# A change to a kernel

A Trainium2 kernel in Tile for eight cores. Each change is traced through the code before it is run; then its result is given, and at the end why.

## The inputs

From the reference program:

~~~python
kernel_name = 'mk_cond_resid_d2_seqx_r8_08b205'
~~~

The reference program's inputs, by name, type and shape, before any split over the cores:

~~~text
x: bfloat16 [128, 32, 256]
cond_2048: bfloat16 [128, 256]
L0_cond_W_emb: bfloat16 [256, 512]
L0_cond_b_emb: bfloat16 [512]
L0_cond_g_norm: bfloat16 [256]
L0_cond_W_qkv: bfloat16 [256, 768]
L0_cond_g_q: bfloat16 [16]
L0_cond_g_k: bfloat16 [16]
L0_cond_W_out: bfloat16 [256, 256]
L1_cond_W_ih: bfloat16 [256, 768]
L1_cond_W_hh: bfloat16 [256, 768]
L1_cond_b_ih: bfloat16 [768]
L1_cond_b_hh: bfloat16 [768]
~~~

## The kernel

This version passes the check below. Lines that stand in the diff are not repeated here, as marked.

~~~python
import concourse.bass as bass
import concourse.tile as tile
from concourse import mybir
from concourse.masks import make_identity
BF = mybir.dt.bfloat16
F32 = mybir.dt.float32
AF = mybir.ActivationFunctionType
OP = mybir.AluOpType
ET = mybir.EngineType
AX = mybir.AxisListType
def input_shard_spec():
    sh = ("core_a", "core_b", "hbm")
    return {"x": (sh, None, None), "cond_2048": (sh, None)}
def kernel(tc, ins, outs):
    nc = tc.nc
    out = outs[0]
    V_, A_, P_, T_ = nc.vector, nc.scalar, nc.gpsimd, nc.tensor
# ... lines 18 to 25 stand in the diff
        wqkv = sb.tile([128, 2, 768], BF, name="wqkv")
        wout = sb.tile([128, 2, 256], BF, name="wout")
        wih = sb.tile([128, 2, 768], BF, name="wih")
        whh = sb.tile([128, 2, 768], BF, name="whh")
        bemb = sb.tile([1, 512], BF, name="bemb")
        gn = sb.tile([1, 256], BF, name="gn")
        gqk = sb.tile([1, 2, 16], BF, name="gqk")
# ... lines 33 to 316 stand in the diff
~~~

## The check

Each version is built for the chip and then run in the instruction-level simulator with its race detector on. The run must end, and the outputs must be finite and agree with the reference within bounds. A version can fail by a data race, a semaphore race, a deadlock, NaN or inf, wrong values, a read of memory that it has not written, or a refusal by the build. The simulator fills memory that was never written with NaN and refuses most reads of bytes that still belong to an earlier tile. Tile gives a tile its slot at its first write; tiles of one tag take their slots in the order in which the code first writes them, while other ready work may be reordered; a deadlock over slots is found when the kernel is built. The race detector takes semaphore waits and drains, with what follows from them, as order. Queue order serves between TensorE's matmuls and transposes, except in the row-tile case below; on another engine it does not order a compute instruction's write after an earlier compute instruction's read, whatever the distance. It also counts as data races, when nothing orders them, two engines on one PSUM bank and 32-partition quadrant, reads included; two matmuls from different row tiles of one tiling mode into one bank and quadrant; and two Pool instructions in which different Q7 cores both read or both write the same 16 partitions, the cores being counted from each operand's start partition. A wait on an engine's compute instruction covers its earlier compute instructions. Most reads of SBUF or PSUM bytes last written under another tensor's name are refused, padding included.

## Change 1, to the kernel above

~~~diff
--- before.py
+++ after.py
@@ -18,8 +18,9 @@
     def row(ap, n):
         return ap.rearrange("(o n) -> o n", o=1)
     def mm(o, l, r, start, stop=True):
-        T_.matmul(o, lhsT=l, rhs=r, start=start, stop=stop, skip_group_check=True)
-    with tc.sbuf_pool(name="sb", bufs=1) as sb:
+        return T_.matmul(o, lhsT=l, rhs=r, start=start, stop=stop, skip_group_check=True)
+    with tc.sbuf_pool(name="sb", bufs=1) as sb, tc.psum_pool(name="ps", bufs=1) as psp:
+        PS = psp.tile([128, 8, 512], F32, name="PS")
         x_sb = sb.tile([128, 4, 256], BF, name="x_sb")
         cond = sb.tile([16, 256], BF, name="cond")
         wemb = sb.tile([128, 2, 512], BF, name="wemb")
@@ -33,284 +34,363 @@
         bias2 = sb.tile([2, 768], BF, name="bias2")
         xin = ins["x"][:, :, :].rearrange("(g j) t c -> g t j c", j=4)
         for g in range(4):
-            nc.sync.dma_start(out=x_sb[32 * g:32 * g + 32], in_=xin[g])
-        nc.scalar.dma_start(out=cond[:], in_=ins["cond_2048"][:, :])
-        nc.scalar.dma_start(out=wemb[:], in_=ins["L0_cond_W_emb"][:, :].rearrange("(k p) n -> p k n", p=128))
-        nc.scalar.dma_start(out=wqkv[:], in_=ins["L0_cond_W_qkv"][:, :].rearrange("(k p) n -> p k n", p=128))
-        nc.gpsimd.dma_start(out=bemb[:], in_=row(ins["L0_cond_b_emb"][:], 512))
-        nc.gpsimd.dma_start(out=gn[:], in_=row(ins["L0_cond_g_norm"][:], 256))
-        nc.gpsimd.dma_start(out=gqk[:, 0], in_=row(ins["L0_cond_g_q"][:], 16))
-        nc.gpsimd.dma_start(out=gqk[:, 1], in_=row(ins["L0_cond_g_k"][:], 16))
-        nc.sync.dma_start(out=wout[:], in_=ins["L0_cond_W_out"][:, :].rearrange("(k p) n -> p k n", p=128))
-        nc.sync.dma_start(out=wih[:], in_=ins["L1_cond_W_ih"][:, :].rearrange("(k p) n -> p k n", p=128))
-        nc.sync.dma_start(out=whh[:], in_=ins["L1_cond_W_hh"][:, :].rearrange("(k p) n -> p k n", p=128))
-        nc.gpsimd.dma_start(out=bias2[0:1, :], in_=row(ins["L1_cond_b_ih"][:], 768))
-        nc.gpsimd.dma_start(out=bias2[1:2, :], in_=row(ins["L1_cond_b_hh"][:], 768))
+            (nc.sync, nc.scalar)[g % 2].dma_start(out=x_sb[32 * g:32 * g + 32], in_=xin[g])
+        nc.sync.dma_start(out=cond[:], in_=ins["cond_2048"][:, :])
+        nc.sync.dma_start(out=wemb[:], in_=ins["L0_cond_W_emb"][:, :].rearrange("(k p) n -> p k n", p=128))
+        nc.sync.dma_start(out=wqkv[:], in_=ins["L0_cond_W_qkv"][:, :].rearrange("(k p) n -> p k n", p=128))
+        P_.dma_start(out=bemb[:], in_=row(ins["L0_cond_b_emb"][:], 512))
+        P_.dma_start(out=gn[:], in_=row(ins["L0_cond_g_norm"][:], 256))
         ident = sb.tile([128, 128], BF, name="ident")
         make_identity(nc, ident[:])
         mask8 = sb.tile([128, 8], BF, name="mask8")
         P_.memset(mask8[:], 1.0)
         P_.affine_select(out=mask8[:], in_=mask8[:], pattern=[[-16, 8]], compare_op=OP.is_ge, fill=0.0, base=0, channel_multiplier=1)
         P_.affine_select(out=mask8[:], in_=mask8[:], pattern=[[16, 8]], compare_op=OP.is_ge, fill=0.0, base=15, channel_multiplier=-1)
-        ones = sb.tile([128, 256], BF, name="ones")
+        P_.dma_start(out=gqk[:, 0], in_=row(ins["L0_cond_g_q"][:], 16))
+        P_.dma_start(out=gqk[:, 1], in_=row(ins["L0_cond_g_k"][:], 16))
+        nc.sync.dma_start(out=wout[:], in_=ins["L0_cond_W_out"][:, :].rearrange("(k p) n -> p k n", p=128))
+        nc.sync.dma_start(out=wih[:], in_=ins["L1_cond_W_ih"][:, :].rearrange("(k p) n -> p k n", p=128))
+        nc.sync.dma_start(out=whh[:], in_=ins["L1_cond_W_hh"][:, :].rearrange("(k p) n -> p k n", p=128))
+        P_.dma_start(out=bias2[0:1, :], in_=row(ins["L1_cond_b_ih"][:], 768))
+        P_.dma_start(out=bias2[1:2, :], in_=row(ins["L1_cond_b_hh"][:], 768))
+        A_.preload_act_table_set("natural_log_exp_and_others")
+        ones = sb.tile([128, 512], BF, name="ones")
         V_.memset(ones[:], 1.0)
+        eps = sb.tile([128, 1], F32, name="eps")
+        V_.memset(eps[:], 1e-6)
         selc = sb.tile([2, 128, 2], BF, name="selc")
         V_.memset(selc[:], 0.5)
         V_.memset(selc[0:1, :, 0], 0.0)
         V_.memset(selc[0:1, :, 1], 1.0)
-        eps = sb.tile([128, 1], F32, name="eps")
-        V_.memset(eps[:], 1e-6)
-        identh = sb.tile([128, 128], BF, name="identh")
-        V_.tensor_scalar_mul(identh[:], ident[:], 0.5)
         bl = sb.tile([128, 4, 32], BF, name="bl")
         V_.memset(bl[:], 0.0)
-        for i in range(4):
-            V_.tensor_copy(bl[:, i, 8 * i:8 * i + 8], mask8[:])
+        qtm = sb.tile([128, 2, 4, 4, 4, 32], BF, name="qtm")
+        P_.memset(qtm[:], 0.0)
+        trz = sb.tile([128, 32, 2], F32, name="trz")
+        P_.memset(trz[:], 0.0)
+        identh = sb.tile([128, 128], BF, name="identh")
         E32 = sb.tile([32, 4, 128], BF, name="E32")
-        V_.tensor_copy(E32[:].rearrange("p i (h d) -> p (i h) d", d=16), ident[0:32, 0:32].unsqueeze(2).to_broadcast([32, 32, 16]))
-        mask4 = sb.tile([128, 4, 32], BF, name="mask4")
-        V_.tensor_copy(mask4[0:64], mask8[0:64, 0:4].unsqueeze(2).to_broadcast([64, 4, 32]))
-        V_.tensor_copy(mask4[64:128], mask8[64:128, 4:8].unsqueeze(2).to_broadcast([64, 4, 32]))
+        mask2 = sb.tile([128, 2, 32], BF, name="mask2")
         mc = sb.tile([128, 2], F32, name="mc")
-        V_.tensor_reduce(mc[:], mask8[:].rearrange("p (a s) -> p s a", s=2), op=OP.add, axis=AX.X)
         idm = sb.tile([128, 2, 128], BF, name="idm")
         wom = sb.tile([128, 2, 2, 256], BF, name="wom")
-        for s in range(2):
-            V_.tensor_scalar_mul(idm[:, s], ident[:], mc[:, s:s + 1])
-            V_.tensor_scalar_mul(wom[:, s], wout[:], mc[:, s:s + 1])
-        qtm = sb.tile([128, 2, 4, 4, 4, 32], BF, name="qtm")
-        P_.memset(qtm[:], 0.0)
         wa = sb.tile([128, 2, 768], BF, name="wa")
         wb = sb.tile([128, 2, 768], BF, name="wb")
         G = sb.tile([128, 2, 16], BF, name="G")
         SH = sb.tile([128, 2, 16], BF, name="SH")
         condT = sb.tile([128, 2, 16], BF, name="condT")
         kcol = sb.tile([128, 1], F32, name="kcol")
+        cols = sb.tile([128, 4], F32, name="cols")
         S = sb.tile([128, 2, 33, 16], BF, name="S")
         Bm = [sb.tile([128, 2, 16], BF, name=f"Bm{i}") for i in range(2)]
         Am = [sb.tile([128, 2, 16], BF, name=f"Am{i}") for i in range(2)]
-        trz = sb.tile([128, 32, 2], F32, name="trz")
-        P_.memset(trz[:], 0.0)
         tz = [sb.tile([128, 32], F32, name=f"tz{i}") for i in range(2)]
         xm = sb.tile([128, 2, 512], BF, name="xm")
+        xms = sb.tile([128, 2, 512], BF, name="xms")
         vt = sb.tile([128, 4, 256], BF, name="vt")
-        kbd = sb.tile([128, 2, 16, 4, 32], BF, name="kbd")
+        kbd = sb.tile([128, 2, 16, 2, 32], BF, name="kbd")
         x2T = sb.tile([128, 2, 32, 16], BF, name="x2T")
-        with tc.psum_pool(name="psA", bufs=1) as ps, tc.sbuf_pool(name="sbA", bufs=2) as sa:
-            pm = ps.tile([128, 512], F32, name="pm")
-            pm2 = pm[:].bitcast(BF) if False else None
+        kqs = sb.tile([128, 4, 512], BF, name="kqs")
+        sq = [sb.tile([128, 512], BF, name=f"sq{i}") for i in range(4)]
+        kh = [sb.tile([128, 512], BF, name=f"kh{i}") for i in range(2)]
+        lnr = [sb.tile([32, 512], F32, name=f"lnr{i}") for i in range(2)]
+        rT = [sb.tile([32, 512], BF, name=f"rT{i}") for i in range(2)]
+        gqx = sb.tile([1, 2, 8, 16], BF, name="gqx")
+        ssq = sb.tile([128, 4], F32, name="ssq")
+        rr = sb.tile([128, 4], F32, name="rr")
+        junk = [sb.tile([128, 256], BF, name=f"junk{i}") for i in range(4)]
+        dg = [sb.tile([128, 128], BF, name=f"dg{i}") for i in range(4)]
+        every = sb.tile([128, 4, 8, 256], BF, name="every")
+        stage = sb.tile([128, 4, 256], BF, name="stage")
+        pm = PS[:, 0]
+        for k in range(2):
+            mm(pm[:, k * 16:k * 16 + 16], cond[:, k * 128:k * 128 + 128], ident[0:16, 0:16], k == 0)
+        V_.tensor_copy(condT[:], pm[:, 0:32].rearrange("p (k b) -> p k b", k=2))
+        for j in range(4):
+            if j % 2 == 0:
+                A_.activation(junk[j][:], x_sb[:, j], AF.Square, accum_out=ssq[:, j:j + 1])
+            else:
+                V_.scalar_tensor_tensor(junk[j][:], x_sb[:, j], 1.0, x_sb[:, j], OP.mult, OP.mult, accum_out=ssq[:, j:j + 1])
+        A_.activation(rr[:], ssq[:], AF.Ln, scale=1.0 / 256, bias=eps[:])
+        A_.activation(rr[:], rr[:], AF.Exp, scale=-0.5)
+        for m in range(2):
+            mm(pm[:, 128 + m:129 + m], gn[:, m * 128:m * 128 + 128], ones[0:1, 0:1], False)
+        for m in range(4):
+            o = pm[:, 64 + m * 16:80 + m * 16]
+            mm(o, bemb[:, m * 128:m * 128 + 128], ones[0:1, 0:16], False)
             for k in range(2):
-                mm(pm[:, k * 16:k * 16 + 16], cond[:, k * 128:k * 128 + 128], ident[0:16, 0:16], k == 0)
-            A_.copy(condT[:], pm[:, 0:32].rearrange("p (k b) -> p k b", k=2))
-            for m in range(4):
-                o = pm[:, 64 + m * 16:80 + m * 16]
-                mm(o, bemb[:, m * 128:m * 128 + 128], ones[0:1, 0:16], False)
+                mm(o, wemb[:, k, m * 128:m * 128 + 128], condT[:, k], False)
+        V_.tensor_copy(cols[:, 0:2], pm[:, 128:130])
+        V_.scalar_tensor_tensor(G[:], pm[:, 64:96].rearrange("p (m b) -> p m b", m=2), 1.0, cols[:, 0:2].unsqueeze(2).to_broadcast([128, 2, 16]), OP.add, OP.mult)
+        V_.tensor_copy(SH[:], pm[:, 96:128].rearrange("p (m b) -> p m b", m=2))
+        bc = lambda a: a.rearrange("p (g j) -> p j g", j=4).unsqueeze(3).to_broadcast([128, 4, 4, 32])
+        tok = lambda a: a.rearrange("p (j g t) -> p j g t", j=4, g=4)
+        for j in range(4):
+            V_.tensor_scalar_mul(dg[j][:], ident[:], rr[:, j:j + 1])
+            for k in range(2):
+                mm(PS[:, 1 + k, j * 128:j * 128 + 128], x_sb[:, j, k * 128:k * 128 + 128], dg[j][:], j == 0)
+        pkq = lambda i: PS[:, 3 + i]
+        for i in range(4):
+            c0 = (256 if i < 2 else 0) + (i % 2) * 128
+            for k in range(2):
+                mm(tok(pkq(i)), wqkv[:, k, c0:c0 + 128], bc(SH[:, k]), k == 0)
+        for k in range(2):
+            V_.tensor_tensor(tok(xm[:, k]), tok(PS[:, 1 + k]), bc(G[:, k]), OP.mult)
+            P_.tensor_tensor(tok(xms[:, k]), tok(xm[:, k]), bc(SH[:, k]), OP.add)
+        for i in range(4):
+            V_.tensor_copy(bl[:, i, 8 * i:8 * i + 8], mask8[:])
+        V_.tensor_copy(E32[:].rearrange("p i (h d) -> p (i h) d", d=16), ident[0:32, 0:32].unsqueeze(2).to_broadcast([32, 32, 16]))
+        V_.tensor_reduce(mc[:], mask8[:].rearrange("p (a s) -> p s a", s=2), op=OP.add, axis=AX.X)
+        V_.tensor_copy(mask2[:], mc[:].unsqueeze(2).to_broadcast([128, 2, 32]))
+        for i in range(4):
+            c0 = (256 if i < 2 else 0) + (i % 2) * 128
+            for k in range(2):
+                mm(pkq(i), wqkv[:, k, c0:c0 + 128], xm[:, k], False)
+        ssb = [PS[:, 7], PS[:, 0]]
+        rbb = [PS[:, 1], PS[:, 7], PS[:, 2], PS[:, 3]]
+        for w in range(2):
+            for i in (2 * w, 2 * w + 1):
+                if w == 0:
+                    A_.copy(kqs[:, i], pkq(i))
+                else:
+                    V_.tensor_copy(kqs[:, i], pkq(i))
+                V_.tensor_tensor(sq[i][:], kqs[:, i], kqs[:, i], OP.mult)
+                mm(ssb[w][0:32, :], bl[:, i], sq[i][:], i % 2 == 0)
+            A_.activation(lnr[w][:], ssb[w][0:32, :], AF.Ln, scale=1.0 / 16, bias=eps[0:32])
+            A_.activation(rT[w][:], lnr[w][:], AF.Exp, scale=-0.5)
+        V_.tensor_copy(gqx[:], gqk[:].unsqueeze(2).to_broadcast([1, 2, 8, 16]))
+        for s in range(2):
+            mm(PS[:, 2, s:s + 1], gqx[:, s].rearrange("o h d -> o (h d)"), ones[0:1, 0:1], s == 0)
+        V_.tensor_copy(cols[:, 2:4], PS[:, 2, 0:2])
+        V_.scalar_tensor_tensor(kcol[:], cols[:, 2:3], 0.25, cols[:, 3:4], OP.mult, OP.mult)
+        for i in range(2):
+            mm(rbb[i], E32[:, i], rT[0][:], True)
+            V_.scalar_tensor_tensor(kh[i][:], kqs[:, i], kcol[:], rbb[i], OP.mult, OP.mult)
+            V_.tensor_tensor(kbd[:, i], kh[i][:].rearrange("p (b k) -> p b k", k=32).unsqueeze(2).to_broadcast([128, 16, 2, 32]), mask2[:].unsqueeze(1).to_broadcast([128, 16, 2, 32]), OP.mult)
+        for i in (2, 3):
+            mm(rbb[i], E32[:, i], rT[1][:], True)
+        def q_mult(c, half):
+            dst = qtm[:, half, c].rearrange("p g j (i t) -> p g (j i) t", t=8)[:, :, 0:16:5, :].rearrange("p g j t -> p j g t")
+            sl = lambda a: tok(a)[:, :, :, c * 8:c * 8 + 8]
+            V_.tensor_tensor(dst, sl(kqs[:, 2 + half]), sl(rbb[2 + half]), OP.mult)
+        for half in range(2):
+            q_mult(0, half)
+        for jj in range(2):
+            pv = PS[:, jj]
+            for j2 in range(2):
+                j = jj * 2 + j2
                 for k in range(2):
-                    mm(o, wemb[:, k, m * 128:m * 128 + 128], condT[:, k], False)
-            for m in range(2):
-                mm(pm[:, 128 + m:129 + m], gn[:, m * 128:m * 128 + 128], ones[0:1, 0:1], False)
-            gqx = sb.tile([1, 2, 8, 16], BF, name="gqx")
-            V_.tensor_copy(gqx[:], gqk[:].unsqueeze(2).to_broadcast([1, 2, 8, 16]))
-            for s in range(2):
-                mm(pm[:, 130 + s:131 + s], gqx[:, s].rearrange("o h d -> o (h d)"), ones[0:1, 0:1], False)
-            cols = sb.tile([128, 4], F32, name="cols")
-            V_.tensor_copy(cols[:], pm[:, 128:132])
-            V_.scalar_tensor_tensor(kcol[:], cols[:, 2:3], 0.25, cols[:, 3:4], OP.mult, OP.mult)
-            V_.scalar_tensor_tensor(G[:], pm[:, 64:96].rearrange("p (m b) -> p m b", m=2), 1.0, cols[:, 0:2].unsqueeze(2).to_broadcast([128, 2, 16]), OP.add, OP.mult)
-            V_.tensor_copy(SH[:], pm[:, 96:128].rearrange("p (m b) -> p m b", m=2))
-            V_.tensor_scalar_mul(S[:, :, 0], condT[:], 2.0)
-            V_.tensor_scalar_mul(Bm[0][:], condT[:], -2.0)
-            ssq = sb.tile([128, 4], F32, name="ssq")
-            rr = sb.tile([128, 4], F32, name="rr")
-            xnT = [ps.tile([128, 512], F32, name=f"xnT{k}") for k in range(2)]
-            for j in range(4):
-                junk = sa.tile([128, 256], BF, name="junk")
-                A_.activation(junk[:], x_sb[:, j], AF.Square, accum_out=ssq[:, j:j + 1])
-            A_.activation(rr[:], ssq[:], AF.Ln, scale=1.0 / 256, bias=eps[:])
-            A_.activation(rr[:], rr[:], AF.Exp, scale=-0.5)
-            for j in range(4):
-                dg = sa.tile([128, 128], BF, name="dg")
-                V_.tensor_scalar_mul(dg[:], ident[:], rr[:, j:j + 1])
-                for k in range(2):
-                    mm(xnT[k][:, j * 128:j * 128 + 128], x_sb[:, j, k * 128:k * 128 + 128], dg[:], j == 0)
-            for k in range(2):
-                xk = xm[:, k].rearrange("p (j g t) -> p j g t", j=4, g=4)
-                bc = lambda a: a.rearrange("p (g j) -> p j g", j=4).unsqueeze(3).to_broadcast([128, 4, 4, 32])
-                V_.tensor_tensor(xk, xnT[k][:].rearrange("p (j g t) -> p j g t", j=4, g=4), bc(G[:, k]), OP.mult)
-                V_.tensor_tensor(xk, xk, bc(SH[:, k]), OP.add)
-            nbank = [ps.tile([128, 512], F32, name=f"nb{i}") for i in range(2)]
-            kqb = [ps.tile([128, 512], F32, name=f"kq{i}") for i in range(2)]
-            pss = pm
-            kqs = sb.tile([128, 4, 512], BF, name="kqs")
-            for i in range(4):
-                pk = kqb[i % 2]
-                c0 = (256 if i < 2 else 0) + (i % 2) * 128
-                for k in range(2):
-                    mm(pk[:], wqkv[:, k, c0:c0 + 128], xm[:, k], k == 0)
-                A_.copy(kqs[:, i], pk[:])
-                sq = sa.tile([128, 512], BF, name="sq")
-                V_.tensor_tensor(sq[:], kqs[:, i], kqs[:, i], OP.mult)
-                mm(pss[0:32, :], bl[:, i], sq[:], i == 0)
-            lnr = sb.tile([32, 512], F32, name="lnr")
-            rT = sb.tile([32, 512], BF, name="rT")
-            A_.activation(lnr[:], pss[0:32, :], AF.Ln, scale=1.0 / 16, bias=eps[0:32])
-            A_.activation(rT[:], lnr[:], AF.Exp, scale=-0.5)
-            for i in range(4):
-                half = i % 2
-                rb = nbank[i % 2]
-                mm(rb[:], E32[:, i], rT[:], True)
-                if i < 2:
-                    kh = sa.tile([128, 512], BF, name="kh")
-                    V_.scalar_tensor_tensor(kh[:], kqs[:, i], kcol[:], rb[:], OP.mult, OP.mult)
-                    V_.tensor_tensor(kbd[:, half], kh[:].rearrange("p (b k) -> p b k", k=32).unsqueeze(2).to_broadcast([128, 16, 4, 32]), mask4[:].unsqueeze(1).to_broadcast([128, 16, 4, 32]), OP.mult)
-                else:
-                    for c in range(4):
-                        dst = qtm[:, half, c].rearrange("p g j (i t) -> p g (j i) t", t=8)[:, :, 0:16:5, :].rearrange("p g j t -> p j g t")
-                        sl = lambda a: a.rearrange("p (j g t) -> p j g t", j=4, g=4)[:, :, :, c * 8:c * 8 + 8]
-                        V_.tensor_tensor(dst, sl(kqs[:, i]), sl(rb[:]), OP.mult)
-            for jj in range(2):
-                pv = nbank[jj]
-                for j2 in range(2):
-                    j = jj * 2 + j2
-                    for k in range(2):
-                        mm(pv[:, j2 * 256:j2 * 256 + 256], xm[:, k, j * 128:j * 128 + 128], wqkv[:, k, 512:768], j2 == 0 and k == 0)
-                A_.copy(vt[:, jj * 2:jj * 2 + 2], pv[:].rearrange("p (j c) -> p j c", j=2))
-        V_.tensor_scalar_mul(wa[:, :, 0:512], whh[:, :, 0:512], 0.25)
-        V_.tensor_scalar_mul(wa[:, :, 512:768], whh[:, :, 512:768], 0.125)
-        V_.tensor_scalar_mul(wb[:, :, 0:512], whh[:, :, 0:512], -0.5)
-        V_.tensor_scalar_mul(wb[:, :, 512:768], whh[:, :, 512:768], -0.25)
-        with tc.psum_pool(name="psB", bufs=1) as ps, tc.sbuf_pool(name="sbB", bufs=2) as sa:
-            for c in range(4):
-                L = ps.tile([128, 2, 512], F32, name="L")
-                for q in range(2):
-                    rows = slice(64 * q, 64 * q + 64)
-                    for half in range(2):
-                        for j in range(4):
+                    mm(pv[:, j2 * 256:j2 * 256 + 256], xms[:, k, j * 128:j * 128 + 128], wqkv[:, k, 512:768], j2 == 0 and k == 0)
+            A_.copy(vt[:, jj * 2:jj * 2 + 2], pv.rearrange("p (j c) -> p j c", j=2))
+        for s in range(2):
+            V_.tensor_scalar_mul(idm[:, s], ident[:], mc[:, s:s + 1])
+            V_.tensor_scalar_mul(wom[:, s], wout[:], mc[:, s:s + 1])
+        pts = [[sb.tile([128, 16, 32], BF, name=f"{n}{i}") for i in range(2)] for n in ("pe", "pt")]
+        oTs = [sb.tile([128, 2, 2, 4, 32], BF, name=f"oT{i}") for i in range(2)]
+        sms = [sb.tile([128, 16], F32, name=f"sm{i}") for i in range(2)]
+        rss = [sb.tile([128, 16], F32, name=f"rs{i}") for i in range(2)]
+        nms = [sb.tile([128, 4, 4], BF, name=f"nm{i}") for i in range(2)]
+        def attention(c):
+            b0 = 4
+            cb = 128 * (c % 2)
+            Lb = PS[:, b0:b0 + 4, cb:cb + 128]
+            pe, pt = pts[0][c % 2], pts[1][c % 2]
+            oT, sm, rs, nm = oTs[c % 2], sms[c % 2], rss[c % 2], nms[c % 2]
+            ops = []
+            def logits(half, jj):
+                for j in (2 * jj, 2 * jj + 1):
+                    for g in range(4):
+                        for r in range(4):
+                            rows = slice(32 * r, 32 * r + 32)
+                            mm(PS[32 * g:32 * g + 32, b0 + r, cb + half * 64:cb + half * 64 + 64], qtm[rows, half, c, g, j],
+                               kbd[rows, half, j * 4 + g].rearrange("p h k -> p (h k)"), half == 0 and j == 0)
+            for half in range(2):
+                for jj in range(2):
+                    ops.append(("P", lambda half=half, jj=jj: logits(half, jj)))
+            def vmax(u):
+                v = Lb[:, 2 * u:2 * u + 2].rearrange("p r (h k) -> p r h k", k=32)
+                V_.tensor_reduce(nm[:, 2 * u:2 * u + 2], v, op=OP.max, axis=AX.X, negate=True)
+            def submax(u):
+                for r in (2 * u, 2 * u + 1):
+                    mm(PS[:, b0 + r, cb:cb + 128].rearrange("p (h k) -> p h k", k=32), ident[:], nm[:, r].unsqueeze(2).to_broadcast([128, 4, 32]), False)
+            def exp(u):
+                A_.activation(pe[:, 8 * u:8 * u + 8].rearrange("p (r h) k -> p r (h k)", r=2), Lb[:, 2 * u:2 * u + 2], AF.Exp)
+            def tr(u):
+                V_.transpose(pt[:, 8 * u:8 * u + 8].rearrange("p h k -> p (h k)"), pe[:, 8 * u:8 * u + 8].rearrange("p h k -> p (h k)"))
+            for u in range(2):
+                ops.append(("D", lambda u=u: vmax(u)))
+                ops.append(("P", lambda u=u: submax(u)))
+                ops.append(("A", lambda u=u: exp(u)))
+            def sums(u):
+                h = slice(8 * u, 8 * u + 8)
+                V_.tensor_reduce(sm[:, h], pe[:, h], op=OP.add, axis=AX.X)
+                V_.reciprocal(rs[:, h], sm[:, h])
+            def norm(u):
+                h = slice(8 * u, 8 * u + 8)
+                P_.tensor_tensor(pe[:, h], pe[:, h], rs[:, h].unsqueeze(2).to_broadcast([128, 8, 32]), OP.mult)
+            for u in range(2):
+                ops.append(("D", lambda u=u: sums(u)))
+                ops.append(("L", lambda u=u: norm(u)))
+                ops.append(("D", lambda u=u: tr(u)))
+            ptv = pt[:].rearrange("p (r f s) x -> p r f s x", r=4, f=2)
+            def av(u):
+                for half in range(2):
+                    for j in range(4):
+                        for r in (2 * u, 2 * u + 1):
+                            h0 = half * 128 + r * 32
                             for g in range(4):
-                                mm(L[32 * g:32 * g + 32, q, half * 128:half * 128 + 128], qtm[rows, half, c, g, j],
-                                   kbd[rows, half, j * 4 + g].rearrange("p h k -> p (h k)"), half == 0 and j == 0)
-                nmax = sa.tile([128, 2, 8], BF, name="nmax")
-                for q in range(2):
-                    V_.tensor_reduce(nmax[:, q], L[:, q, 0:256].rearrange("p (h k) -> p h k", k=32), op=OP.max, axis=AX.X, negate=True)
-                    mm(L[:, q, 0:256].rearrange("p (h k) -> p h k", k=32), ident[:], nmax[:, q].unsqueeze(2).to_broadcast([128, 8, 32]), False)
-                pt = sa.tile([128, 16, 32], BF, name="pt")
-                pe = sa.tile([128, 16, 32], BF, name="pe")
-                for q in range(2):
-                    A_.activation(pe[:, q * 8:q * 8 + 8], L[:, q, 0:256].rearrange("p (h k) -> p h k", k=32), AF.Exp)
-                V_.transpose(pt[:].rearrange("p h k -> p (h k)"), pe[:].rearrange("p h k -> p (h k)"))
-                O = ps.tile([128, 4, 512], F32, name="O")
-                ptv = pt[:].rearrange("p (q f a s) x -> p q f a s x", q=2, f=2, a=2, s=2)
-                for q in range(2):
-                    for hp in range(2):
-                        cg = (q * 2 + hp) * 32
-                        for g in range(4):
-                            rows = slice(32 * g, 32 * g + 32)
-                            mm(O[cg:cg + 32, g, 128:256].rearrange("p (f s x) -> p f s x", f=2, s=2), ones[rows, 0:32], ptv[rows, q, :, hp], True)
-                for half in range(2):
-                    for q in range(2):
-                        for hp in range(2):
-                            cg = (q * 2 + hp) * 32
-                            h0 = half * 128 + (q * 2 + hp) * 32
-                            for j in range(4):
-                                for g in range(4):
-                                    rows = slice(32 * g, 32 * g + 32)
-                                    ov = O[cg:cg + 32, g, 0:128].rearrange("p (f s j t) -> p f s j t", f=2, s=2, j=4)
-                                    mm(ov[:, half, :, j, :], vt[rows, j, h0:h0 + 32], ptv[rows, q, half, hp, :, j * 8:j * 8 + 8], False)
-                sm = sa.tile([128, 4, 128], F32, name="sm")
-                A_.activation(sm[:], O[:, :, 128:256], AF.Ln)
-                A_.activation(sm[:], sm[:], AF.Exp, scale=-1.0)
-                oT = sa.tile([128, 2, 2, 4, 32], BF, name="oT")
-                V_.tensor_tensor(oT[:].rearrange("p f s g x -> p g (f s) x"), O[:, :, 0:128].rearrange("p g (h x) -> p g h x", x=32), sm[:].rearrange("p g (h x) -> p g h x", x=32), OP.mult)
-                X = ps.tile([128, 2, 4, 4, 8], F32, name="X")
+                                rows = slice(32 * g, 32 * g + 32)
+                                ov = PS[32 * r:32 * r + 32, b0 + g, cb:cb + 128].rearrange("p (f s j t) -> p f s j t", f=2, s=2, j=4)
+                                mm(ov[:, half, :, j, :], vt[rows, j, h0:h0 + 32], ptv[rows, r, half, :, j * 8:j * 8 + 8], half == 0 and j == 0)
+            for u in range(2):
+                ops.append(("P", lambda u=u: av(u)))
+            hx = lambda a: a.rearrange("p g (h x) -> p g h x", x=32)
+            oTv = oT[:].rearrange("p f s g x -> p g (f s) x")
+            def evo(u):
+                A_.copy(oTv[:, 2 * u:2 * u + 2], hx(PS[:, b0 + 2 * u:b0 + 2 * u + 2, cb:cb + 128]))
+            for u in range(2):
+                ops.append(("A", lambda u=u: evo(u)))
+            X = PS[:, 6, 256:512].rearrange("p (m g j t) -> p m g j t", m=2, g=4, j=4)
+            def proj_x():
                 for m in range(2):
                     for j in range(4):
                         mm(X[:, m, :, j, :], x_sb[:, j, m * 128:m * 128 + 128], ident[:].rearrange("p (g t) -> p g t", g=4)[:, :, c * 8:c * 8 + 8], m == 0 and j == 0)
+            def proj_o(m):
+                xo = X[:, m].rearrange("p g j t -> p (g j t)")
+                for s in range(2):
+                    mm(xo, idm[:, s], oT[:, m, s].rearrange("p g x -> p (g x)"), False)
+                for half in range(2):
+                    for s in range(2):
+                        mm(xo, wom[:, s, half, m * 128:m * 128 + 128], oT[:, half, s].rearrange("p g x -> p (g x)"), False)
+            ops.append(("P", proj_x))
+            ops.append(("P", lambda: proj_o(0)))
+            ops.append(("P", lambda: proj_o(1)))
+            def evx():
+                A_.copy(x2T[:, :, c * 8:c * 8 + 8, :].rearrange("p m t b -> p m b t"), X.rearrange("p m g j t -> p m (g j) t"))
+            ops.append(("A", evx))
+            return ops
+        atts = [attention(c) for c in range(4)]
+        for e, f in atts[0][:4]:
+            f()
+        for half in range(2):
+            q_mult(1, half)
+        for e, f in atts[0][4:]:
+            f()
+        A_.preload_act_table_set("exp_and_others")
+        V_.tensor_scalar_mul(wb[:, :, 0:512], whh[:, :, 0:512], -0.5)
+        V_.tensor_scalar_mul(wb[:, :, 512:768], whh[:, :, 512:768], -0.25)
+        V_.tensor_scalar_mul(wa[:, :, 0:512], whh[:, :, 0:512], 0.25)
+        V_.tensor_scalar_mul(wa[:, :, 512:768], whh[:, :, 512:768], 0.125)
+        V_.tensor_scalar_mul(S[:, :, 0], condT[:], 2.0)
+        V_.tensor_scalar_mul(Bm[0][:], condT[:], -2.0)
+        V_.tensor_scalar_mul(identh[:], ident[:], 0.5)
+        for c in range(2, 4):
+            for half in range(2):
+                q_mult(c, half)
+        R = [PS[:, 0, 0:256], PS[:, 2, 0:256]]
+        Z = [PS[:, 0, 256:512], PS[:, 2, 256:512]]
+        N = [PS[:, 1], PS[:, 3]]
+        so = PS[:, 7, 256:320]
+        nn = PS[:, 7, 320:352]
+        def warm(n):
+            for _ in range(n):
+                mm(PS[:, 7, 384:512], ident[:], ones[:, 0:128], False)
+        def gi_bias(g, gate):
+            p = g % 2
+            onev = ones[0:2, 0:128].rearrange("p (t b) -> p t b", t=8)
+            for c in range(2):
+                m = slice(gate * 256 + c * 128, gate * 256 + c * 128 + 128)
+                if gate < 2:
+                    Wv = (R, Z)[gate][p].rearrange("p (t c b) -> p t c b", t=8, c=2)
+                    mm(Wv[:, :, c, :], bias2[:, m], onev, gate == 0 and c == 0)
+                else:
+                    Nv = N[p].rearrange("p (t c b s) -> p t c b s", t=8, c=2, s=2)
+                    mm(Nv[:, :, c, :, :].rearrange("p t b s -> p t (b s)"), bias2[:, m], selc[:].rearrange("p (t b) s -> p t (b s)", t=8), c == 0)
+        def gi_main(g, gate):
+            p = g % 2
+            xs = lambda k: x2T[:, k, g * 8:(g + 1) * 8, :]
+            for c in range(2):
+                m = slice(gate * 256 + c * 128, gate * 256 + c * 128 + 128)
+                for k in range(2):
+                    if gate < 2:
+                        o = (R, Z)[gate][p].rearrange("p (t c b) -> p t c b", t=8, c=2)[:, :, c, :]
+                    else:
+                        o = N[p].rearrange("p (t c b s) -> p t c b s", t=8, c=2, s=2)[:, :, c, :, 1]
+                    mm(o, wih[:, k, m], xs(k), False)
+        def hmm(t, gate, W, v):
+            p = (t // 8) % 2
+            tl = t % 8
+            for c in range(2):
+                m = slice(gate * 256 + c * 128, gate * 256 + c * 128 + 128)
+                for k in range(2):
+                    if gate < 2:
+                        mm((R, Z)[gate][p][:, tl * 32 + c * 16:tl * 32 + c * 16 + 16], W[:, k, m], v[:, k, :], False)
+                    else:
+                        mm(N[p][:, tl * 64 + c * 32:tl * 64 + c * 32 + 32].rearrange("p (b s) -> p b s", s=2), W[:, k, m],
+                           v[:, k, :].unsqueeze(2).to_broadcast([128, 16, 2]), False)
+        v3 = lambda a: a.rearrange("p (c b) -> p c b", c=2)
+        with tc.collective(replica_groups=[list(range(8))], shared_outs=[every[:]], sems=4) as cc, \
+                tc.manual_schedule(engines={ET.PE, ET.Activation, ET.DVE}):
+            def out_pe(c):
                 for m in range(2):
-                    xo = X[:, m].rearrange("p g j t -> p (g j t)")
-                    for s in range(2):
-                        mm(xo, idm[:, s], oT[:, m, s].rearrange("p g x -> p (g x)"), False)
-                    for half in range(2):
-                        for s in range(2):
-                            mm(xo, wom[:, s, half, m * 128:m * 128 + 128], oT[:, half, s].rearrange("p g x -> p (g x)"), False)
-                A_.copy(x2T[:, :, c * 8:c * 8 + 8, :].rearrange("p m t b -> p m b t"), X[:].rearrange("p m g j t -> p m (g j) t"))
-        every = sb.tile([128, 4, 8, 256], BF, name="every")
-        stage = sb.tile([128, 4, 256], BF, name="stage")
-        with tc.psum_pool(name="psC", bufs=1) as ps, tc.collective(replica_groups=[list(range(8))], shared_outs=[every[:]], sems=4) as cc:
-            R = [ps.tile([128, 512], F32, name=f"R{i}") for i in range(2)]
-            Z = [ps.tile([128, 512], F32, name=f"Z{i}") for i in range(2)]
-            N = [ps.tile([128, 512], F32, name=f"N{i}") for i in range(2)]
-            act = ps.tile([128, 512], F32, name="act")
-            misc = ps.tile([128, 512], F32, name="misc")
-            so = act[:, 0:64]
-            nn = act[:, 64:96]
-            def gi_ops(g):
-                p = g % 2
-                xs = lambda k: x2T[:, k, g * 8:(g + 1) * 8, :]
-                Rv = R[p][:, 0:256].rearrange("p (t c b) -> p t c b", t=8, c=2)
-                Zv = Z[p][:, 0:256].rearrange("p (t c b) -> p t c b", t=8, c=2)
-                Nv = N[p][:].rearrange("p (t c b s) -> p t c b s", t=8, c=2, s=2)
-                ops = []
-                onev = ones[0:2, 0:128].rearrange("p (t b) -> p t b", t=8)
-                for gate, W in ((0, Rv), (1, Zv)):
-                    for c in range(2):
-                        m = slice(gate * 256 + c * 128, gate * 256 + c * 128 + 128)
-                        o = W[:, :, c, :]
-                        ops.append((o, bias2[:, m], onev, c == 0))
-                        for k in range(2):
-                            ops.append((o, wih[:, k, m], xs(k), False))
-                for c in range(2):
-                    m = slice(512 + c * 128, 512 + c * 128 + 128)
-                    ops.append((Nv[:, :, c, :, :].rearrange("p t b s -> p t (b s)"), bias2[:, m], selc[:].rearrange("p (t b) s -> p t (b s)", t=8), c == 0))
-                    for k in range(2):
-                        ops.append((Nv[:, :, c, :, 1], wih[:, k, m], xs(k), False))
-                return ops
-            def hmm(t, gate, W, v):
-                p = (t // 8) % 2
-                tl = t % 8
-                for c in range(2):
-                    m = slice(gate * 256 + c * 128, gate * 256 + c * 128 + 128)
-                    for k in range(2):
-                        if gate < 2:
-                            mm((R, Z)[gate][p][:, tl * 32 + c * 16:tl * 32 + c * 16 + 16], W[:, k, m], v[:, k, :], False)
-                        else:
-                            mm(N[p][:, tl * 64 + c * 32:tl * 64 + c * 32 + 32].rearrange("p (b s) -> p b s", s=2), W[:, k, m],
-                               v[:, k, :].unsqueeze(2).to_broadcast([128, 16, 2]), False)
-            def emit_out(c):
-                for m in range(2):
-                    o = misc[:, m * 128:m * 128 + 128]
+                    o = PS[:, 5, 256 + m * 128:384 + m * 128]
                     mm(o, x2T[:, m, c * 8:c * 8 + 8, :].rearrange("p t b -> p (t b)"), ident[:], m == 0)
                     mm(o, S[:, m, c * 8 + 1:c * 8 + 9, :].rearrange("p t b -> p (t b)"), identh[:], False)
-                V_.tensor_copy(stage[:, c], misc[:, 0:256])
+            def out_ev(c):
+                A_.copy(stage[:, c], PS[:, 5, 256:512])
+            def out_send(c):
                 cc.remote_dma_broadcast_einops(every[:, c], stage[:, c], remote_sem=cc.sems[c], repeat="R p f -> S p R f")
                 cc.wait_inc(cc.sems[c], 16, acquire=[every[:, c]])
                 for t in range(8):
                     nc.sync.dma_start(out=out[:, c * 8 + t, :].rearrange("(r b) e -> b r e", r=8), in_=every[t * 16:t * 16 + 16, c])
-            for o in gi_ops(0):
-                mm(*o)
-            pend = []
+            for gate in range(3):
+                gi_bias(0, gate)
+            for e, f in atts[1][:4]:
+                f()
+            fill = {}
+            def put(t, *fs):
+                fill.setdefault(t, []).extend(fs)
+            for c in range(1, 4):
+                b = 8 * (c - 1)
+                P = [f for e, f in atts[c] if e == "P"]
+                A = [f for e, f in atts[c] if e == "A"]
+                D = [f for e, f in atts[c] if e == "D"]
+                L = [f for e, f in atts[c] if e == "L"]
+                if c > 1:
+                    put(b - 2, P[0], P[1])
+                    put(b - 1, P[2], P[3], D[0])
+                else:
+                    put(0, D[0])
+                put(b, D[1], P[4], A[0], lambda c=c: gi_bias(c, 0))
+                put(b + 1, P[5], A[1], D[2], L[0], lambda c=c: gi_bias(c, 1), lambda c=c: gi_bias(c, 2))
+                put(b + 2, D[4], L[1], D[3], lambda c=c: out_pe(c - 1))
+                put(b + 3, D[5], P[6], lambda c=c: out_ev(c - 1), lambda c=c: out_send(c - 1))
+                put(b + 4, P[7], A[2], A[3])
+                put(b + 5, P[8], P[9], P[10], A[4])
+                put(b + 6, lambda c=c: gi_main(c, 0))
+                put(b + 7, lambda c=c: gi_main(c, 2), lambda c=c: gi_main(c, 1))
             for t in range(32):
                 p = (t // 8) % 2
                 tl = t % 8
-                if tl == 0 and t < 24:
-                    pend = gi_ops(t // 8 + 1)
                 q = t % 2
                 if t > 0:
                     for gate in (0, 1, 2):
                         hmm(t, gate, wa, Am[q])
                 for gate in (0, 1, 2):
+                    if t == 0:
+                        gi_main(0, gate)
                     hmm(t, gate, wb, Bm[q])
-                for o in pend[:3]:
-                    mm(*o)
-                pend = pend[3:]
                 A_.activation(trz[:, :, 1], R[p][:, tl * 32:tl * 32 + 32], AF.Tanh, scale=0.5)
                 A_.activation(tz[q][:], Z[p][:, tl * 32:tl * 32 + 32], AF.Tanh, scale=0.5)
                 V_.tensor_tensor_scan(so, trz[:].rearrange("p a s -> p (a s)"), N[p][:, tl * 64:tl * 64 + 64], 0.0, OP.mult, OP.add)
                 An = Am[1 - q][:]
                 Bn = Bm[1 - q][:]
-                v3 = lambda a: a.rearrange("p (c b) -> p c b", c=2)
                 V_.scalar_tensor_tensor(An, v3(tz[q][:]), 1.0, S[:, :, t], OP.add, OP.mult)
                 A_.activation(nn, so.rearrange("p (a s) -> p a s", s=2)[:, :, 1], AF.Tanh)
                 V_.scalar_tensor_tensor(Bn, v3(tz[q][:]), 1.0, v3(nn), OP.subtract, OP.mult)
                 V_.scalar_tensor_tensor(S[:, :, t + 1], An, 0.5, Bn, OP.mult, OP.subtract)
-                if tl == 7:
-                    emit_out(t // 8)
+                for f in fill.get(t, []):
+                    f()
+            out_pe(3)
+            out_ev(3)
+            out_send(3)
~~~

### Trace

1. The diff, hunk by hunk.
 - `mm` now returns the instruction. One PSUM tile `PS` [128, 8, 512] F32 replaces all PSUM pools; it is 16 KiB per partition, all eight banks.
 - Input DMAs change queues. Pool constants move, `preload_act_table_set` is added, and `ones` grows to 512 columns.
 - Scratch tiles that rotated (`junk`, `dg`, `sq`, `kh`) become persistent lists in `sb`.
 - Front end: half of the sums of squares go to VectorE. The SH term enters q and k through PSUM, and V uses a new `xms` made on Pool.
 - Attention: four row tiles (`rows = 32 * r`), banks 4 to 7, columns `cb = 128 * (c % 2)`. Softmax is normalised on Pool, and X sits in bank 6, columns 256:512.
 - GRU: R and Z share bank 0 or 2, N is bank 1 or 3, and `so` and `nn` are in bank 7.
 - Attention chunks 1 to 3, the gate pre-work and the output go into a table `fill` keyed by step, under `tc.manual_schedule`.
 - `emit_out` at `tl == 7` is gone; `out_pe`, `out_ev` and `out_send` come from `fill` and once after the loop.

2. Front-end banks. `pm` is bank 0. `k == 0` starts it, and later groups at columns 64 to 129 use start False on cleared bits, so they overwrite once and then add. The x transposes use banks 1 and 2 with start at `j == 0`; q and k use banks 3 to 6 with start on the SH matmul at `k == 0`, and the later xm matmuls add. The result W·SH + W·(xn·G) matches the old W·(xn·G + SH). `xms` is Pool work on SBUF only, from partition 0 in every operand. It closes.

3. Does the split norm matmul read bad rows of `rT`? `bl[:, i]` places sums in rows 8i to 8i+7 of 32. For w = 0, rows 16 to 31 are zero sums. Ln(1e-6) is finite and Exp gives about 1000. `E32[:, 0]` and `E32[:, 1]` select rows 0 to 15, so the rest is multiplied by zero. All values stay finite.

4. Do the reused banks lose live data? `rbb[1]` is bank 7, whose sums are read into `lnr[0]` before `rT[0]` exists. `rbb[2]` and `rbb[3]` are banks 2 and 3; `q_mult(2..3)` reads them before `gi_bias(1, ...)` is written in the code. V goes to banks 0 and 1 after `lnr[1]` and `kh[0]` have used them. No loss here.

5. Row tiles. Logits send row tile r to bank 4+r; `av` sends row tile g to bank 4+g. Row tile i therefore always meets bank 4+i, so the Trainium skill's PSUM warning about different row tiles in one bank and quadrant is not met. Chunk indices: `kbd` rows hold two heads, `mask2` has two columns, and 2 × 32 = 64 output columns per half. `ptv` with r=4, f=2, s=2 covers 16 heads. Shapes agree.

6. Do start flags clear a live group? `logits` starts at half 0, j 0; half 1 finds clear bits and overwrites. `submax` adds to set bits. In the list for one chunk, P is four logits, two submax, two av, `proj_x` and two `proj_o`. For c = 2: logits at steps 6 and 7, submax at 8 and 9, and the `out_pe` start in bank 5 at step 10, after submax; av at 11 and 12. `proj_x` and `proj_o` run together at step 13. The bits are safe in the manual schedule.

7. Attention order at c = 1, by hand. D is vmax0, vmax1, sums0, tr0, sums1, tr1. Step 0: vmax0, vmax1, submax0, exp0. Step 1: submax1, exp1, sums0, norm0. Step 2: sums1, norm1, tr0. Step 3: tr1, av0. Each transpose follows its Pool norm, and each av follows both exps and its transpose. Step 5 ends with `evx`, which writes x2T for t = 8 to 15. Steps 6 and 7 run `gi_main(1, ...)`, before step 8 uses group 1. It closes.

8. Gate banks. `gi_bias(c, 0)` starts the bank holding both R and Z, and Z's bias follows with start False. At step 8(c-1) group c-2 of the same parity has finished. N has its own start. This holds for c = 1, 2, 3.

9. Output timing. Are the states that `out_pe` reads written by then? The line is `put(b + 2, D[4], L[1], D[3], lambda c=c: out_pe(c - 1))` with `b = 8 * (c - 1)`. For c = 1, b = 0, so `out_pe(0)` runs at step 2. It reads `S[:, m, c * 8 + 1:c * 8 + 9, :]` with inner c = 0, that is S[1] to S[8].
 The writer is `V_.scalar_tensor_tensor(S[:, :, t + 1], ...)`, one slice per step. Fill functions run at the end of the iteration, so after step 2 the written slices are S[0] (from condT), S[1], S[2] and S[3].
 S[4] to S[8] are written at steps 3 to 7. The old code called `emit_out(t // 8)` at `tl == 7`, when S[8] existed.

10. Does anything delay that matmul? It stands before steps 3 to 7 in the code, so those writes follow it as write-after-read and cannot feed it. PE, ScalarE and VectorE are also listed in `manual_schedule`. No memset of `S` exists in the diff; only `S[:, :, 0]` is preset.
 The other trips repeat the fault: c = 2 reads S[9..16] at step 10, when S[11] is the last; c = 3 reads S[17..24] at step 18, when S[19] is the last. Only the final `out_pe(3)` is on time.

11. What the bytes hold. `S` is a persistent `sb` tile with bufs=1, and `sb` is opened first. No printed pool released memory to it, so slices 4 to 8 were never written and hold NaN. In `out_pe` S is the stationary operand: its 128 columns are (t, b), and the moving operand is `identh`. The NaN columns make output rows for t = 3 to 7 NaN in bank 5, columns 256:512. `out_ev(0)` copies that to `stage` at step 3, and the broadcast carries it to all cores and to `out`.

12. Remaining places. `out_send` keeps one semaphore per chunk and sends before it waits. `stage[:, c]` and `every[:, c]` are separate per chunk. New tiles total roughly 100 KiB per partition at most, far from the limit. How the builder treats `preload_act_table_set` and the STT `accum_out` is not in the printed lines.

13. Weighing. The attention, bank and flag work holds as traced. The certain fault on every schedule is that `out_pe(0)` reads S[4..8] five steps before they exist, and chunks 1 and 2 do likewise. Because the memory was never written, rather than left by an earlier tile, it should surface as NaN in the matmul result at step 2. A direct refusal as an unwritten read is the near alternative. The forecast is failure by NaN.

Verdict before the run: it produces NaN or inf (chance of passing: 3 in 100).

### Result

The version read memory that it had not written, or went out of bounds.

~~~text
concourse.bass_interp.WorkerFailure: Worker process crashed during simulation: 1 (exit code 1), 2 (exit code 1), 3 (exit code 1), 4 (exit code 1), 5 (exit code 1), 6 (exit code 1), 7 (exit code 1), 8 (exit code 1)
Worker 1 raised RuntimeError: Attempt to read data for sbuf tensor S_165 (id: 38) accessed memory that's partially uninitialized
(The other workers' errors are in this exception's `raised`, and on stderr.)
~~~

## Trying a fix

Step 9 found this fault: the partly uninitialized S_165 of the message is tile `S`, and `out_pe(0)` at step 2 reads S[4] to S[8] unwritten. Each output must follow step 8c-1. The two `put` lines carry the slip for all three trips.

~~~diff
--- before.py
+++ after.py
@@ -364,6 +364,8 @@
                 put(b, D[1], P[4], A[0], lambda c=c: gi_bias(c, 0))
                 put(b + 1, P[5], A[1], D[2], L[0], lambda c=c: gi_bias(c, 1), lambda c=c: gi_bias(c, 2))
-                put(b + 2, D[4], L[1], D[3], lambda c=c: out_pe(c - 1))
-                put(b + 3, D[5], P[6], lambda c=c: out_ev(c - 1), lambda c=c: out_send(c - 1))
+                put(b + 2, D[4], L[1], D[3])
+                put(b + 3, D[5], P[6])
+                put(b + 10, lambda c=c: out_pe(c - 1))
+                put(b + 11, lambda c=c: out_ev(c - 1), lambda c=c: out_send(c - 1))
                 put(b + 4, P[7], A[2], A[3])
                 put(b + 5, P[8], P[9], P[10], A[4])
~~~

The outputs of chunks 0 to 2 now run at steps 10, 18 and 26, after S[8], S[16] and S[24] exist, and leave at steps 11, 19 and 27. All are below 32. The start flag in bank 5 comes after both submax steps and before av starts; av uses columns below 256, so the output's data survive. A race or wrong value that the crash hid is the remaining risk. A pass is expected. Chance of passing: 80 in 100.

The patched version passed the check.

The run confirms that the moved outputs cure the refused read, and that nothing else in the change fails this check; it was not run on a chip. The patch orders `out_pe` after the slices it reads and silences nothing. The outputs of chunks 0 to 2 stand later in the code than in the earlier kernel, which sent each at its chunk's last step: chunk 0's states are complete at step 7 but leave from step 11. Chunk 2 could be multiplied at step 24 instead of 26, as no attention work remains after step 21.

## Why change 1 failed

The deciding rule is the check's: most reads of memory that the version has not written, this matmul's read of `S` among them, are refused at the read. The earlier kernel was protected by `if tl == 7`, under which `emit_out(t // 8)` ran once the chunk's last slice was written. A chip (not run) would be harmed: the failing version sends rows built from whatever SBUF held, for five of the eight time steps of each of chunks 0 to 2.

The trace in hindsight. The forecast was wrong in kind: it expected NaN, and the run refused the read. The cause was reached, in steps 9 and 10.

Step 11 is false in how the fault shows, "the broadcast carries it to all cores": the run stopped on the read of `S`, so nothing was carried. Step 13 is false in the same way, "it should surface as NaN in the matmul result"; it called the refusal only "the near alternative".

Step 13 is also false in "reads S[4..8] five steps before they exist": S[4] comes one step later, at step 3, and S[8] five later, at step 7.

Step 12 left `preload_act_table_set` and `accum_out` open; both stand in the patched version, which passed.

To carry over. When output work is moved into a table keyed by loop step, compare for each entry the last slice it reads with the last slice written by the point in that step where the entry runs. Where such a read, by a plain matmul as here, covers SBUF bytes never written, expect the simulator to refuse the read itself.
